# A change to a kernel

A Trainium2 kernel in raw Bass. Each change is traced through the code before it is run; then its result is given, and at the end why.

## The inputs

From the reference program:

~~~python
kernel_name = 'mk_hybrid_d1_jaxref_r8_59cd37'
~~~

The reference program's inputs, by name, type and shape:

~~~text
L0_attn_a_resid: float32 [16, 256, 128]
L0_attn_a_norm_w: float32 [128]
L0_attn_a_skip_w: float32 [256, 128]
L0_attn_a_in_w: float32 [256, 128]
L0_attn_a_conv_w: float32 [256, 1, 4]
L0_attn_a_conv_b: float32 [256]
L0_attn_a_wd1: float32 [64, 256]
L0_attn_a_wd2: float32 [256, 64]
L0_attn_a_wd2_b: float32 [256]
L0_attn_a_wb: float32 [16, 256]
L0_attn_a_wc: float32 [16, 256]
L0_attn_a_A_log: float32 [256, 16]
L0_attn_a_W_D: float32 [256]
L0_attn_a_out_w: float32 [128, 256]
L0_attn_b_W: float32 [400, 128]
L0_ffn_wqkv: float32 [2, 128, 1536]
L0_ffn_q_scale: float32 [2, 64]
L0_ffn_k_scale: float32 [2, 64]
L0_ffn_wo: float32 [2, 512, 128]
L0_ffn_ln_g: float32 [2, 128]
L0_ffn_ln_b: float32 [2, 128]
L0_ffn_w1: float32 [2, 128, 682]
L0_ffn_b1: float32 [2, 682]
L0_ffn_w2: float32 [2, 341, 128]
L0_ffn_b2: float32 [2, 128]
~~~

## The kernel

This version passes the check below. Parts that the changes do not touch are left out, as marked.

~~~python
from contextlib import ExitStack
import concourse.bass as bass
from concourse import mybir
P = 128
F32 = mybir.dt.float32
BF16 = mybir.dt.bfloat16
ALU = mybir.AluOpType
ACT = mybir.ActivationFunctionType
AX = mybir.AxisListType
NSEQ, L, D = 16, 256, 128
T = L // P
E, NS, DD, CONV = 256, 16, 64, 4
EC = E // P
GN = 2
NG = NS // GN
H, DH, W = 8, 64, 64
INNER = H * DH
HID = int(D * 4 * 2 / 3)
HC = (HID + P - 1) // P
HR = [min(P, HID - c * P) for c in range(HC)]
PH, PS = 16, 8
PG = PH // 4
LN_EPS = 1e-5
AHEAD = 2
LN_PARTS = 2
LN_PART = NSEQ // LN_PARTS
CALLS = 2
class Stream:
    def __init__(self, sem, steps):
        self.sem, self.steps = sem, steps
        self.index = {s: n for n, s in enumerate(steps)}
        assert len(self.index) == len(steps)
        self.at = 0
        self.credit = AHEAD * len(steps)
    def __call__(self, i, step):
        return (i + (AHEAD - 1)) * len(self.steps) + (self.index[step] + 1)
    def all(self, i):
        return (i + AHEAD) * len(self.steps)
    def done(self, step):
        assert self.steps[self.at % len(self.steps)] == step, (self.steps[self.at % len(self.steps)], step)
        self.at += 1
        return self.sem, 1
class Stages:
    def __init__(self, new_sem, name, order, stages):
        self.order = order.split()
        self.stage = {s: n for n, st in enumerate(stages) for s in st.split()}
        self.streams = [Stream(new_sem(f"{name}_{n}"), mine) if mine else None for n, mine in
                        enumerate([[s for s in self.order if self.stage[s] == n] for n in range(len(stages))])]
    def at(self, i, step):
        stream = self.streams[self.stage[step]]
        return stream.sem, stream(i, step)
    def done(self, step):
        return self.streams[self.stage[step]].done(step)
def run_windows(eng, stages, step, count):
    n = 1 + max(stages.stage.values())
    def window(k, parity, live):
        for s in stages.order:
            lag = stages.stage[s]
            if lag in live:
                step(s, k - lag, (parity - lag) % 2)
    odd = (count - n + 1) % 2
    for k in range(1, n + odd):
        window(k, k % 2, range(min(k, n)))
    with eng.Fori(0, (count - n + 1) // 2) as p:
        for b in range(2):
            window(2 * p + (n + odd + b), (n + odd + b) % 2, range(n))
    for k in range(count + 1, count + n):
        window(k, k % 2, range(k - count, n))
F_STAGES = [
# ... lines 70 to 74 left out
F_ORDER = {
# ... lines 76 to 81 left out
P_STAGES = [
# ... lines 83 to 89 left out
P_ORDER = {
# ... lines 91 to 93 left out
    "pe": "bc00 s00 OT0 bc01 s01 OT1 bc02 s02 xT bc03 g s03 bc10 pT00 s10 o00 pT01 s11 o01 pT02 hgT bc11 s12 pT03 v "
        "bc12 s13 o02 o03 pT10 bc13 q0 pT11 o10 q1 pT12 o11 k0 pT13 o12 k1 o13",
    "act": "e00 ab00 e01 ab01 e02 xTe p00 ab02 abs e03 ab03 p01 exp ln ab10 p02 e10 ab11 p03 e11 ab12 e12 p10 "
        "ab13 p11 e13 qc0 p12 qc1 p13",
    "pool": "x"}
M_STAGES = [
    "sq me rr xr xT xTe xe skip gate xs u bc ue hi r1 mid mid2 lo z abs exp ln pos delta xx dx",
    "bc0 a0 c0 bx0 h0 hc0 y0 bc1 a1 c1 bx1 h1 hc1 y1 bc2 a2 c2 bx2 h2 hc2 y2 bc3 a3 c3 bx3 h3 hc3 y3 bc4 "
    "a4 c4 bx4 h4 hc4 y4 bc5 a5 c5 bx5 h5 hc5 y5 bc6 a6 c6 bx6 h6 hc6 y6 bc7 a7 c7 bx7 h7 hc7 y7",
    "ys yg out x"]
M_ORDER = {
    "dve": "ys bx0 xr h0 bx1 yg h1 bx2 x h2 bx3 h3 bx4 h4 bx5 ue h5 bx6 h6 bx7 hi h7 pos r1 mid2 delta mid lo",
    "pe": "bc0 bc1 xT bc2 xe bc3 out skip y0 bc4 u bc5 y1 bc6 y2 z y3 bc7 bc y4 y5 y6 y7",
    "act": "sq a0 c0 a1 c1 xTe a2 c2 a3 xs gate c3 a4 c4 a5 a6 c5 abs exp c6 a7 ln c7",
    "pool": "me rr hc0 hc1 hc2 hc3 hc4 hc5 hc6 xx hc7 dx"}
def run_layers(eng, stages, step, count):
    n = 1 + max(stages.stage.values())
    assert n == 3 and count % 2 == 0
    def window(k, parity, live, layer_of):
        for s in stages.order:
            lag = stages.stage[s]
            if lag in live:
                layer = layer_of(lag)
                step(s, layer, k - lag - layer * count, (parity - lag) % 2)
    for k in (1, 2):
        window(k, k % 2, range(k), lambda lag: 0)
    for layer in range(2):
        with eng.Fori(0, (count - 2) // 2) as p:
            for b in (1, 0):
                window(2 * p + (layer * count + 4 - b), b, range(n), lambda lag: layer)
        if layer == 0:
            for k in (count + 1, count + 2):
                window(k, k % 2, range(n), lambda lag: int(k - lag > count))
    for k in (2 * count + 1, 2 * count + 2):
        window(k, k % 2, range(k - 2 * count, n), lambda lag: 1)
def build(nc, ins, out):
    with ExitStack() as ctx:
        def sb(name, shape, dt=F32):
            return ctx.enter_context(nc.sbuf_tensor(name, shape, dt))
        m_ctx = ExitStack()
        def m_sb(name, shape, dt=F32):
            return m_ctx.enter_context(nc.sbuf_tensor(name, shape, dt))
        def sem(name):
            return ctx.enter_context(nc.semaphore(name))
        bank = [ctx.enter_context(nc.psum_tensor(f"bank{n}", [P, 512], F32)) for n in range(2)]
        pair = [ctx.enter_context(nc.psum_tensor(f"pair{n}", [P, 1024], F32)) for n in range(3)]
        X = sb("X", [P, NSEQ, L])
        Z = sb("Z", [P, NSEQ, L])
        ident = sb("ident", [P, P])
        identb = sb("identb", [P, P], BF16)
        sel = sb("sel", [96, 32, P], BF16)
# ... lines 145 to 159 left out
        const_set = sem("const_set")
        stored = sem("stored")
        consts = [(ident[:], "ident"), (identb[:], "identb"), (sel[:], "sel"), (band[:], "band"), (tri[:], "tri"),
                  (shift[:], "shift"), (carry[:], "carry")]
        mw = dict(
            in_w=sb("m_in_w", [P, E]), skip_w=sb("m_skip_w", [P, E]), wd1=sb("m_wd1", [P, EC, DD]),
            wbc=sb("m_wbc", [P, EC, 2 * NS]), wd2=sb("m_wd2", [DD, E]), out_w=sb("m_out_w", [P, EC, D]),
            norm_w=sb("m_norm_w", [P, 1]), conv_b=sb("m_conv_b", [P, EC]),
            wd2_b=sb("m_wd2_b", [P, EC]), A_log=sb("m_A_log", [P, EC, NS]), W_D=sb("m_W_D", [P, EC]))
        consts += [(t[:], "m_" + n) for n, t in mw.items()]
        m_A = sb("m_A", [P, EC, NS])
        m_a = sb("m_a", [P, 2, GN, EC, L])
        pe_m, act_m, dve_m, pool_m = (Stages(sem, "m_" + e, M_ORDER[e], M_STAGES) for e in ("pe", "act", "dve", "pool"))
        ln_stats, ln_z = sem("ln_stats"), sem("ln_z")
        ln_moments, ln_var, ln_centred, ln_rstd = (sem("ln_" + n) for n in ("moments", "var", "centred", "rstd"))
# ... lines 175 to 198 left out
        m_inc = m_sb("m_inc", [P, CONV, E])
        m_xT = m_sb("m_xT", [P, CONV - 1 + L])
        m_sq = m_sb("m_sq", [P, T, P])
        m_ss = m_sb("m_ss", [P, T])
        m_rr = m_sb("m_rr", [P, T])
        m_xr = m_sb("m_xr", [P, T, P])
        m_xs = m_sb("m_xs", [P, 2, EC, L])
        m_gate = m_sb("m_gate", [P, 2, EC, L])
        m_u = m_sb("m_u", [DD, L])
        m_r = m_sb("m_r", [32, 2, L])
        m_mid = m_sb("m_mid", [32, L], BF16)
        m_bc = m_sb("m_bc", [96, 2, L], BF16)
        m_t = m_sb("m_t", [P, 3, EC, L])
        m_pos = m_sb("m_pos", [P, EC, L])
        m_delta = m_sb("m_delta", [P, 2, EC, L])
        m_dx = m_sb("m_dx", [P, 2, EC, L])
        m_xx = m_sb("m_xx", [P, 2, L])
        m_bx = m_sb("m_bx", [P, 2, GN, EC, L])
        m_h = m_sb("m_h", [P, 2, GN, EC, L])
        m_c = m_sb("m_c", [P, 2, GN, L])
        m_hc = m_sb("m_hc", [P, 2, GN, EC, L])
        m_y = m_sb("m_y", [P, EC, L])
        m_yg = m_sb("m_yg", [P, EC, L])
        m_ctx.close()
# ... lines 223 to 268 left out
        def credit(eng, *streams):
            for s in streams:
                for t in s.streams if isinstance(s, Stages) else [s]:
                    if t:
                        eng.sem_inc(t.sem, t.credit)
        def half(t, k):
            return t[:, 512 * k:512 * k + 512]
        m_xe_ps = half(pair[0], 0).rearrange("p (c l) -> p c l", c=EC)
        m_sk_ps = half(pair[0], 1).rearrange("p (c l) -> p c l", c=EC)
        m_xT_ps = bank[0][:, 0:L]
        m_u_ps = bank[0][0:DD, 0:L]
        m_bc_ps = bank[0][0:2 * NS, L:2 * L]
        m_y_ps = bank[1][:].rearrange("p (c l) -> p c l", c=EC)
        def m_bcast(g, k):
            return half(pair[1 + g % 2], k).rearrange("p (n l) -> p n l", n=GN)
        def seq(t, i):
            return t[:, i - 1, :]
        def tiles(ap):
            return ap.rearrange("p (t d) -> p t d", t=T)
        def m_before(stages, i, step, g, back):
            return stages.at(i if g >= back else i - 1, f"{step}{(g - back) % NG}")
        M_LAST = NG - 1
        def m_pe(pe, s, i, b):
            k, g = s.rstrip("0123456789"), int("0" + s[len(s.rstrip("0123456789")):])
            if s == "xT":
                pe.wait_ge(*dve_m.at(i, "xr"))
                pe.wait_ge(*dve_m.at(i - 1, "lo"))
                for t in range(T):
                    mm = nc.tensor.transpose(m_xT_ps[:, t * P:t * P + P], m_xr[:, t, :], ident[:])
            elif s == "xe" or s == "skip":
                pe.wait_ge(*act_m.at(i, "xTe"))
                if s == "xe":
                    pe.wait_ge(const_set, 15)
                    pe.wait_ge(*dve_m.at(i - 1, "pos"))
                    for c in range(EC):
                        for j in range(CONV):
                            mm = nc.tensor.matmul(m_xe_ps[:, c, :], m_inc[:, j, c * P:c * P + P], m_xT[:, j:j + L],
                                                  start=j == 0, stop=j == CONV - 1)
                else:
                    pe.wait_ge(*act_m.at(i - 1, "gate"))
                    for c in range(EC):
                        mm = nc.tensor.matmul(m_sk_ps[:, c, :], mw["skip_w"][:, c * P:c * P + P], m_xT[:, CONV - 1:],
                                              start=True, stop=True)
            elif s == "u" or s == "bc":
                pe.wait_ge(*act_m.at(i, "xs"))
                o, w = (m_u_ps, mw["wd1"]) if s == "u" else (m_bc_ps, mw["wbc"])
                for c in range(EC):
                    mm = nc.tensor.matmul(o, w[:, c, :], m_xs[:, b, c, :], start=c == 0, stop=c == EC - 1)
            elif s == "z":
                pe.wait_ge(*dve_m.at(i, "ue"))
                pe.wait_ge(*act_m.at(i, "xs"))
                for c in range(EC):
                    mm = nc.tensor.matmul(m_xe_ps[:, c, :], mw["wd2"][:, c * P:c * P + P], m_u[:], start=True, stop=True)
            elif k == "bc":
                pe.wait_ge(*dve_m.at(i, "lo"))
                pe.wait_ge(*m_before(dve_m, i, "bx", g, 2))
                pe.wait_ge(*m_before(act_m, i, "c", g, 2))
                for c in range(2):
                    for n in range(GN):
                        mm = nc.tensor.matmul(m_bcast(g, c)[:, n, :], sel[:, c * NS + g * GN + n, :], m_bc[:, b, :],
                                              start=True, stop=True)
            elif k == "y":
                pe.wait_ge(*pool_m.at(i, f"hc{g}"))
                if g == 0:
                    pe.wait_ge(*dve_m.at(i - 1, "x"))
                for n in range(GN):
                    mm = nc.tensor.matmul(bank[1][:], ident[:], m_hc[:, g % 2, n].rearrange("p c l -> p (c l)"),
                                          start=g == 0 and n == 0, stop=g == NG - 1 and n == GN - 1)
            elif s == "out":
                pe.wait_ge(*dve_m.at(i, "yg"))
                for t in range(T):
                    for c in range(EC):
                        mm = nc.tensor.matmul(bank[1][:, t * P:t * P + P], m_yg[:, c, t * P:t * P + P],
                                              mw["out_w"][:, c, :], start=c == 0, stop=c == EC - 1)
            mm.then_inc(*pe_m.done(s))
        def m_act(act, s, i, b, z_at):
            k, g = s.rstrip("0123456789"), int("0" + s[len(s.rstrip("0123456789")):])
            if s == "sq":
                act.wait_ge(*pool_m.at(i - 1, "me"))
                for t in range(T):
                    op = nc.scalar.activation(m_sq[:, t, :], tiles(seq(Z, z_at))[:, t, :], ACT.Square,
                                              accum_out=m_ss[:, t:t + 1])
            elif s == "xTe":
                act.wait_ge(*pe_m.at(i, "xT"))
                act.wait_ge(*pe_m.at(i - 1, "skip"))
                op = nc.scalar.activation(m_xT[:, CONV - 1:], m_xT_ps, ACT.Copy, scale=mw["norm_w"][:])
            elif s == "gate":
                act.wait_ge(*pe_m.at(i, "skip"))
                act.wait_ge(*dve_m.at(i - 2, "yg"))
                op = nc.scalar.activation(m_gate[:, b], m_sk_ps, ACT.Silu)
                nc.scalar.preload_act_table_set("natural_log_exp_and_others")
            elif s == "xs":
                act.wait_ge(*pe_m.at(i, "xe"))
                act.wait_ge(*dve_m.at(i - 2, "ys"))
                for c in range(EC):
                    op = nc.scalar.activation(m_xs[:, b, c, :], m_xe_ps[:, c, :], ACT.Silu, bias=mw["conv_b"][:, c:c + 1])
            elif s == "abs":
                act.wait_ge(*pe_m.at(i, "z"))
                for c in range(EC):
                    op = nc.scalar.activation(m_t[:, 0, c, :], m_xe_ps[:, c, :], ACT.Abs, bias=mw["wd2_b"][:, c:c + 1])
            elif s == "exp":
                act.wait_ge(*act_m.at(i, "abs"))
                op = nc.scalar.activation(m_t[:, 1], m_t[:, 0], ACT.Exp, scale=-1.0)
            elif s == "ln":
                act.wait_ge(*act_m.at(i, "exp"))
                act.wait_ge(*dve_m.at(i - 1, "delta"))
                op = nc.scalar.activation(m_t[:, 2], m_t[:, 1], ACT.Ln, bias=ones[:, 0:1])
            elif k == "a":
                act.wait_ge(const_set, 14)
                act.wait_ge(*dve_m.at(i, "delta"))
                act.wait_ge(*m_before(dve_m, i, "h", g, 2))
                for n in range(GN):
                    for c in range(EC):
                        op = nc.scalar.activation(m_a[:, g % 2, n, c, 1:L], m_delta[:, b, c, 1:L], ACT.Exp,
                                                  scale=m_A[:, c, g * GN + n:g * GN + n + 1])
            elif k == "c":
                act.wait_ge(*pe_m.at(i, f"bc{g}"))
                act.wait_ge(*m_before(pool_m, i, "hc", g, 2))
                op = nc.scalar.activation(m_c[:, g % 2], m_bcast(g, 1), ACT.Copy)
            op.then_inc(*act_m.done(s))
        def m_dve(dve, s, i, b, z_at):
            k, g = s.rstrip("0123456789"), int("0" + s[len(s.rstrip("0123456789")):])
            if s == "xr":
                dve.wait_ge(*pool_m.at(i, "rr"))
                dve.wait_ge(*pe_m.at(i - 1, "xT"))
                for t in range(T):
                    op = nc.vector.tensor_scalar(m_xr[:, t, :], tiles(seq(Z, z_at))[:, t, :], m_rr[:, t:t + 1],
                                                 float(D) ** 0.5, ALU.mult, ALU.mult)
            elif s == "ue":
                dve.wait_ge(*pe_m.at(i, "u"))
                dve.wait_ge(*pe_m.at(i - 1, "z"))
                op = nc.vector.tensor_copy(m_u[:], m_u_ps)
            elif s == "hi":
                dve.wait_ge(*pe_m.at(i, "bc"))
                dve.wait_ge(*pe_m.at(i - 2, f"bc{M_LAST}"))
                op = nc.vector.tensor_copy(m_bc[0:32, b], m_bc_ps)
            elif s == "r1":
                dve.wait_ge(*dve_m.at(i, "hi"))
                op = nc.vector.tensor_tensor(m_r[:, 0], m_bc_ps, m_bc[0:32, b], ALU.subtract)
            elif s == "mid":
                dve.wait_ge(*dve_m.at(i, "r1"))
                op = nc.vector.tensor_copy(m_mid[:], m_r[:, 0])
            elif s == "mid2":
                dve.wait_ge(*dve_m.at(i, "r1"))
                op = nc.vector.tensor_copy(m_bc[32:64, b], m_r[:, 0])
            elif s == "lo":
                dve.wait_ge(*dve_m.at(i, "mid"))
                op = nc.vector.tensor_tensor(m_bc[64:96, b], m_r[:, 0], m_mid[:], ALU.subtract)
            elif s == "pos":
                dve.wait_ge(*act_m.at(i, "abs"))
                for c in range(EC):
                    op = nc.vector.tensor_scalar(m_pos[:, c, :], m_xe_ps[:, c, :], mw["wd2_b"][:, c:c + 1], 0.0,
                                                 ALU.add, ALU.max)
            elif s == "delta":
                dve.wait_ge(*dve_m.at(i, "pos"))
                dve.wait_ge(*act_m.at(i, "ln"))
                dve.wait_ge(*act_m.at(i - 2, f"a{M_LAST}"))
                op = nc.vector.tensor_tensor(m_delta[:, b], m_pos[:], m_t[:, 2], ALU.add)
            elif k == "bx":
                dve.wait_ge(*pe_m.at(i, f"bc{g}"))
                dve.wait_ge(*pool_m.at(i, "dx"))
                dve.wait_ge(*m_before(dve_m, i, "h", g, 2))
                op = nc.vector.tensor_tensor(m_bx[:, g % 2], m_dx[:, b].unsqueeze(1).broadcast_to([P, GN, EC, L]),
                                             m_bcast(g, 0).unsqueeze(2).broadcast_to([P, GN, EC, L]), ALU.mult)
            elif k == "h":
                dve.wait_ge(*dve_m.at(i, f"bx{g}"))
                dve.wait_ge(*act_m.at(i, f"a{g}"))
                dve.wait_ge(*m_before(pool_m, i, "hc", g, 2))
                flat = "p n c l -> p (n c l)"
                op = nc.vector.tensor_tensor_scan(m_h[:, g % 2].rearrange(flat), m_a[:, g % 2].rearrange(flat),
                                                  m_bx[:, g % 2].rearrange(flat), 0.0, ALU.mult, ALU.add)
            elif s == "ys":
                dve.wait_ge(*pe_m.at(i, f"y{M_LAST}"))
                for c in range(EC):
                    op = nc.vector.scalar_tensor_tensor(out=m_y[:, c, :], in0=m_xs[:, b, c, :], scalar=mw["W_D"][:, c:c + 1],
                                                        in1=m_y_ps[:, c, :], op0=ALU.mult, op1=ALU.add)
            elif s == "yg":
                dve.wait_ge(*dve_m.at(i, "ys"))
                dve.wait_ge(*pe_m.at(i - 1, "out"))
                op = nc.vector.tensor_tensor(m_yg[:], m_y[:], m_gate[:, b], ALU.mult)
            elif s == "x":
                dve.wait_ge(*pe_m.at(i, "out"))
                dve.wait_ge(*pool_m.at(i, "xx"))
                op = nc.vector.tensor_tensor(seq(X, z_at), m_xx[:, b], bank[1][:, 0:L], ALU.add)
            op.then_inc(*dve_m.done(s))
        def m_pool(pool, s, i, b, z_at):
            k, g = s.rstrip("0123456789"), int("0" + s[len(s.rstrip("0123456789")):])
            if s == "me":
                pool.wait_ge(*act_m.at(i, "sq"))
                pool.wait_ge(*dve_m.at(i - 1, "xr"))
                op = nc.gpsimd.tensor_tensor(m_rr[:], m_ss[:], eps_sum[:], ALU.add)
            elif s == "rr":
                pool.wait_ge(*pool_m.at(i, "me"))
                op = nc.gpsimd.tensor_tensor(m_rr[:], m_rr[:], mhalf[:, 0:T], ALU.pow)
            elif s == "xx":
                pool.wait_ge(*dve_m.at(i - 2, "x"))
                op = nc.gpsimd.tensor_tensor(m_xx[:, b], seq(X, z_at), seq(Z, z_at), ALU.add)
            elif s == "dx":
                pool.wait_ge(*dve_m.at(i, "delta"))
                pool.wait_ge(*dve_m.at(i - 2, f"bx{M_LAST}"))
                op = nc.gpsimd.tensor_tensor(m_dx[:, b], m_delta[:, b], m_xs[:, b], ALU.mult)
            elif k == "hc":
                pool.wait_ge(*dve_m.at(i, f"h{g}"))
                pool.wait_ge(*act_m.at(i, f"c{g}"))
                pool.wait_ge(*m_before(pe_m, i, "y", g, 2))
                for n in range(GN):
                    op = nc.gpsimd.tensor_tensor(m_hc[:, g % 2, n], m_h[:, g % 2, n],
                                                 m_c[:, g % 2, n].unsqueeze(1).broadcast_to([P, EC, L]), ALU.mult)
            op.then_inc(*pool_m.done(s))
        def ln_dve(dve, k, ready):
            dve.wait_ge(*ready)
            for i in range(NSEQ):
                for t in range(T):
                    op = nc.vector.bn_stats(lst[:, i, t, :], tiles(X[:, i, :])[:, t, :])
                op.then_inc(ln_stats, 1)
            for half_ in range(LN_PARTS):
                dve.wait_ge(ln_stats, k * NSEQ + (half_ + 1) * LN_PART)
                for i in range(half_ * LN_PART, (half_ + 1) * LN_PART):
                    for t in range(T):
                        op = nc.vector.bn_aggr(lmv[:, i, t, :], lst[:, i, t, :])
                op.then_inc(ln_moments, 1)
            for half_ in range(LN_PARTS):
                q = slice(half_ * LN_PART, (half_ + 1) * LN_PART)
                x, z = (v[:, q, :].rearrange("p i (t d) -> p (i t) d", t=T) for v in (X, Z))
                wide = [P, LN_PART * T, D]
                dve.wait_ge(ln_moments, k * LN_PARTS + half_ + 1)
                nc.vector.tensor_tensor(z, x, lmv[:, q, :, 0].rearrange("p i t -> p (i t)").unsqueeze(2)
                                        .broadcast_to(wide), ALU.subtract).then_inc(ln_centred, 1)
                dve.wait_ge(ln_centred, k * LN_PARTS + half_ + 1)
                dve.wait_ge(ln_rstd, k * LN_PARTS + half_ + 1)
                nc.vector.tensor_tensor(z, z, lrs[:, q, :].rearrange("p i t -> p (i t)").unsqueeze(2)
                                        .broadcast_to(wide), ALU.mult).then_inc(ln_z, LN_PART)
        def ln_pool(pool, k):
            for half_ in range(LN_PARTS):
                q = slice(half_ * LN_PART, (half_ + 1) * LN_PART)
                pool.wait_ge(ln_moments, k * LN_PARTS + half_ + 1)
                nc.gpsimd.tensor_tensor(lve[:, q, :], lmv[:, q, :, 1], eps[:].rearrange("p (i t) -> p i t", t=T),
                                        ALU.add).then_inc(ln_var, 1)
                pool.wait_ge(ln_var, k * LN_PARTS + half_ + 1)
                nc.gpsimd.tensor_tensor(lrs[:, q, :].rearrange("p i t -> p (i t)"),
                                        lve[:, q, :].rearrange("p i t -> p (i t)"),
                                        mhalf[:, 0:LN_PART * T], ALU.pow).then_inc(ln_rstd, 1)
        QK = pair[0][:].rearrange("p (x h d) -> p (x h) d", x=2, h=H)
        SC = pair[1][:].rearrange("p (j k) -> p j k", j=4)
        PT_PS = half(pair[2], 0)
        O_PS = half(pair[2], 1)
        KEYS = [(0, P), (P - W, L)]
        def slot(h):
            return (h % 2) * 2 + (h // 2) % 2
        def part_before(t, g):
            return (f"{t}{g - 1}" if g else f"{t - 1}1", 0) if (t, g) != (0, 0) else ("11", 1)
        def f_pe(pe, s, i, b, n):
# ... lines 521 to 526 left out
            elif k == "qk":
                t, = a
                pe.wait_ge(*dve_f.at(i, "hT"))
                pe.wait_ge(*(dve_f.at(i, "kn0") if t else dve_f.at(i - 1, "kn1")))
                if t == 0:
                    pe.wait_ge(f_first_loaded, 16 * len(f_first) * n)
# ... lines 533 to 542 left out
            elif k == "T":
                t, x = a
                pe.wait_ge(*dve_f.at(i, f"qs{t}"))
                pe.wait_ge(*act_f.at(i, "ve1" if (t, x) == (0, 0) else f"Te{t}0" if x else "Te01"))
                for c in range(4):
                    h = x * H + 2 * c
# ... lines 549 to 564 left out
            elif k == "pT":
# ... lines 566 to 569 left out
                else:
                    n, back = part_before(t, g)
                    pe.wait_ge(*(dve_f.at(i - back, f"pe{n}1") if n[0] == "1" else act_f.at(i - back, f"pe{n}0")))
                for j in range(4):
                    mm = nc.tensor.transpose(PT_PS[:, j * P:j * P + P], f_p[:, t, j, y * P:y * P + P], ident[:])
# ... lines 575 to 585 left out
            elif k == "oT":
                t, = a
                pe.wait_ge(*dve_f.at(i, f"on{t}1"))
                pe.wait_ge(*(act_f.at(i, "oe0") if t else dve_f.at(i - 1, "z2")))
                for c in range(4):
                    mm = nc.tensor.transpose(bank[1][:, c * P:c * P + P],
# ... lines 592 to 623 left out
        def f_act(act, s, i, b):
            k, a = s.rstrip("0123456789"), [int(x) for x in s[len(s.rstrip("0123456789")):]]
            if k == "sq":
                t, = a
                act.wait_ge(*pe_f.at(i, f"qk{t}"))
                act.wait_ge(*(dve_f.at(i, "ss0") if t else dve_f.at(i - 1, "ss1")))
                op = nc.scalar.activation(f_sq[:], pair[0][:], ACT.Square)
            elif k == "ve":
# ... lines 632 to 635 left out
            elif k == "Te":
# ... lines 637 to 639 left out
                T_PS = bank[0][:].rearrange("p (c k) -> p c k", c=4)
# ... lines 641 to 647 left out
            elif k == "p":
                t, g = a
                k0, k1 = KEYS[t]
                act.wait_ge(*dve_f.at(i, f"nm{t}{g}"))
                act.wait_ge(*(pe_f.at(i, f"pT{t}0{t}") if g else pe_f.at(i - 1, f"pT{t}1{t}")))
                for j in range(4):
                    op = nc.scalar.activation(f_p[:, t, j, k0:k1], SC[:, j, k0:k1], ACT.Exp, bias=f_nm[:, g, j:j + 1])
# ... lines 655 to 813 left out
        def p_head(g, j):
            return 4 * g + j
        def p_place(g, j):
            return 2 * (g // 2) + j % 2, 2 * (g % 2) + j // 2
        OT_PS = bank[1][:].rearrange("p (g q) -> p g q", g=PG)
        O_HEADS = bank[0][:].rearrange("p (h d) -> p h d", h=PH)
        def p_before(stages, i, step, t, g, back):
            n = PG * t + g - back
            return stages.at(i if n >= 0 else i - 1, f"{step}{n % (T * PG) // PG}{n % PG}")
        P_LAST = f"{T - 1}{PG - 1}"
        def p_pe(pe, s, i, b):
# ... lines 825 to 887 left out
            elif k == "OT":
                t, = a
                pe.wait_ge(*dve_p.at(i, "ot1"))
                pe.wait_ge(*(dve_p.at(i, "y0") if t else dve_p.at(i, "ot0")))
                for g in range(PG):
                    mm = nc.tensor.transpose(bank[0][:, g * P:g * P + P], p_oT[:, t, g, :], ident[:])
            mm.then_inc(*pe_p.done(s))
        def p_act(act, s, i, b):
            k, a = s.rstrip("0123456789"), [int(x) for x in s[len(s.rstrip("0123456789")):]]
            if s == "xTe":
                act.wait_ge(*pe_p.at(i, "xT"))
                act.wait_ge(*pe_p.at(i - 1, "v"))
                act.wait_ge(*pe_p.at(i - 1, "k1"))
# ... lines 901 to 904 left out
            elif s == "exp":
                act.wait_ge(*act_p.at(i, "abs"))
                op = nc.scalar.activation(p_t[:, 1], p_t[:, 0], ACT.Exp, scale=-1.0)
            elif s == "ln":
                act.wait_ge(*act_p.at(i, "exp"))
                act.wait_ge(*dve_p.at(i - 1, "lg"))
                op = nc.scalar.activation(p_t[:, 2], p_t[:, 1], ACT.Ln, bias=ones[0:PH, 0:1])
# ... lines 912 to 919 left out
            elif k == "e":
                t, g = a
                n = P * (t + 1)
                act.wait_ge(*pe_p.at(i, f"bc{t}{g}"))
                act.wait_ge(*dve_p.at(i, "he"))
                act.wait_ge(*p_before(dve_p, i, "u", t, g, 2))
# ... lines 926 to 945 left out
        def p_dve(dve, s, i, b, z_at):
            k, a = s.rstrip("0123456789"), [int(x) for x in s[len(s.rstrip("0123456789")):]]
            if s == "zc":
                dve.wait_ge(ln_z, 3 * NSEQ)
                dve.wait_ge(*pe_p.at(i - 1, "xT"))
                op = nc.vector.tensor_scalar(p_zc[:], seq(Z, z_at), 1.0, None, ALU.mult)
            elif s == "min":
                dve.wait_ge(*act_p.at(i, "abs"))
                dve.wait_ge(*dve_p.at(i - 1, "hg"))
                op = nc.vector.tensor_scalar(p_t[:, 3], bank[0][0:PH, 0:L], 0.0, None, ALU.min)
            elif s == "lg":
                dve.wait_ge(*act_p.at(i, "ln"))
                dve.wait_ge(*dve_p.at(i, "min"))
                op = nc.vector.tensor_tensor(p_t[:, 4], p_t[:, 3], p_t[:, 2], ALU.subtract)
# ... lines 960 to 966 left out
            elif s == "hi":
                dve.wait_ge(*dve_p.at(i, "hg"))
                dve.wait_ge(*pe_p.at(i - 2, "bc" + P_LAST))
                op = nc.vector.tensor_copy(p_g3[0:PH, b], p_hg[:])
            elif s == "r1":
                dve.wait_ge(*dve_p.at(i, "hi"))
                op = nc.vector.tensor_tensor(p_t[:, 4], p_hg[:], p_g3[0:PH, b], ALU.subtract)
            elif s == "mid":
                dve.wait_ge(*dve_p.at(i, "r1"))
                op = nc.vector.tensor_copy(p_mid[:], p_t[:, 4])
            elif s == "mid2":
                dve.wait_ge(*dve_p.at(i, "r1"))
                op = nc.vector.tensor_copy(p_g3[32:32 + PH, b], p_t[:, 4])
            elif s == "lo":
                dve.wait_ge(*dve_p.at(i, "mid"))
                op = nc.vector.tensor_tensor(p_g3[64:64 + PH, b], p_t[:, 4], p_mid[:], ALU.subtract)
            elif s == "he":
# ... lines 984 to 1036 left out
        def p_pool(pool, s, i, b, x_at):
            pool.wait_ge(*dve_p.at(i, "y1"))
            nc.gpsimd.tensor_tensor(seq(X, x_at), seq(X, x_at), p_y[:].rearrange("p t h d -> p (t h d)"),
                                    ALU.add).then_inc(*pool_p.done(s))
        block = ctx.enter_context(nc.Block())
        @block.sync
# ... lines 1043 to 1065 left out
        NC = len(consts)
        @block.tensor
        def _(pe):
            credit(pe, pe_m, pe_f, pe_p)
            pe.wait_ge(loaded, 16 * NC)
            run_windows(pe, pe_m, lambda s, i, b: m_pe(pe, s, i, b), NSEQ)
            for call in range(CALLS):
                if call:
                    run_windows(pe, pe_p, lambda s, i, b: p_pe(pe, s, i, b), NSEQ)
                run_layers(pe, pe_f, lambda s, layer, at, b: f_pe(pe, s, (2 * call + layer) * NSEQ + at, b,
                                                                  2 * call + layer + 1), NSEQ)
        @block.scalar
        def _(act):
            credit(act, act_m, act_f, act_p)
            act.wait_ge(loaded, 16 * NC)
            act.wait_ge(const_set, 12)
            nc.scalar.activation(m_A[:], mw["A_log"][:], ACT.Exp).then_inc(const_set, 1)
            act.wait_ge(ln_z, NSEQ)
            run_windows(act, act_m, lambda s, i, b: m_act(act, s, i, b, i), NSEQ)
            for call in range(CALLS):
                if call:
                    act.wait_ge(zeroed, 4)
                    nc.scalar.preload_act_table_set("natural_log_exp_and_others")
                    run_windows(act, act_p, lambda s, i, b: p_act(act, s, i, b), NSEQ)
                act.wait_ge(zeroed, 6 if call else 2)
                run_layers(act, act_f, lambda s, layer, at, b: f_act(act, s, (2 * call + layer) * NSEQ + at, b), NSEQ)
        @block.vector
        def _(dve):
            credit(dve, dve_m, dve_f, dve_p)
            ln_dve(dve, 0, (x_loaded, 16 * NSEQ))
            dve.wait_ge(loaded, 16 * NC)
            dve.wait_ge(const_set, 13)
            nc.vector.tensor_scalar(m_A[:], m_A[:], -1.0, None, ALU.mult).then_inc(const_set, 1)
            nc.vector.tensor_tensor(m_inc[:], m_taps[:], mw["in_w"][:].unsqueeze(1).broadcast_to([P, CONV, E]),
                                    ALU.mult).then_inc(const_set, 1)
            run_windows(dve, dve_m, lambda s, i, b: m_dve(dve, s, i, b, i), NSEQ)
            ln_dve(dve, 1, dve_m.at(NSEQ, "x"))
            for call in range(CALLS):
                if call:
                    run_windows(dve, dve_p, lambda s, i, b: p_dve(dve, s, i, b, i), NSEQ)
                    ln_dve(dve, 3, pool_p.at(NSEQ, "x"))
                dve.wait_ge(ln_z, (2 + 2 * call) * NSEQ)
# ... lines 1108 to 1110 left out
                for half_ in range(LN_PARTS):
                    q = slice(half_ * LN_PART, (half_ + 1) * LN_PART)
                    nc.vector.tensor_tensor(X[:, q, :], X[:, q, :], Z[:, q, :], ALU.add).then_inc(x_done, LN_PART)
                if call == 0:
                    ln_dve(dve, 2, (x_done, NSEQ))
        @block.gpsimd
        def _(pool):
            credit(pool, pool_m, pool_f, pool_p)
            nc.gpsimd.memset(ones[:], 1.0).then_inc(const_set, 1)
            nc.gpsimd.memset(mhalf[:], -0.5).then_inc(const_set, 1)
            nc.gpsimd.memset(m_xT[:, 0:CONV - 1], 0.0).then_inc(const_set, 1)
            nc.gpsimd.memset(m_a[:, :, :, :, 0:1], 0.0).then_inc(const_set, 1)
            nc.gpsimd.memset(f_hT[:, 0:1], 0.0).then_inc(const_set, 1)
            nc.gpsimd.memset(f_v[:, :, :, :, DH:DH + 1].rearrange("p b t h d -> p (b t) h d"), 1.0).then_inc(const_set, 1)
            nc.gpsimd.memset(f_p[:], 0.0).then_inc(const_set, 1)
            nc.gpsimd.memset(p_v[:, :, :, :, 0:PS + 1].rearrange("p b t h d -> p (b t) h d"), 1.0).then_inc(const_set, 1)
            nc.gpsimd.memset(p_v[:, :, :, :, PS + 1:].rearrange("p b t h d -> p (b t) h d"), 0.0).then_inc(const_set, 1)
            nc.gpsimd.memset(p_g3[:], 0.0).then_inc(const_set, 1)
            nc.gpsimd.memset(eps[:], LN_EPS).then_inc(const_set, 1)
            nc.gpsimd.memset(eps_sum[:], LN_EPS * D).then_inc(const_set, 1)
            pool.wait_ge(const_set, 12)
            ln_pool(pool, 0)
            run_windows(pool, pool_m, lambda s, i, b: m_pool(pool, s, i, b, i), NSEQ)
            ln_pool(pool, 1)
            for call in range(CALLS):
                if call:
                    run_windows(pool, pool_p, lambda s, i, b: p_pool(pool, s, i, b, i), NSEQ)
                    ln_pool(pool, 3)
                pool.wait_ge(*(pool_p.at(NSEQ, "x") if call else dve_m.at(NSEQ, "x")))
                for b in range(2):
                    nc.gpsimd.memset(f_qT[:, b], 0.0).then_inc(zeroed, 1)
# ... lines 1142 to 1150 left out
    sel = np.zeros((96, 32, P), np.float32)
# ... lines 1152 to 1175 left out
def lay_out(np, a):
    def chunks(w):
        return w.reshape(-1, P, w.shape[-1]).transpose(1, 0, 2)
    def col(v):
        return v.reshape(-1, P).T
    m, f = "L0_attn_a_", "L0_ffn_"
    out = {"x": a[m + "resid"]}
    out["m_in_w"] = a[m + "in_w"].T
    out["m_skip_w"] = a[m + "skip_w"].T
    out["m_wd1"] = chunks(a[m + "wd1"].T)
    out["m_wbc"] = chunks(np.concatenate([a[m + "wb"], a[m + "wc"]], 0).T)
    out["m_wd2"] = a[m + "wd2"].T
    out["m_out_w"] = chunks(a[m + "out_w"].T)
    out["m_norm_w"] = a[m + "norm_w"][:, None]
    out["m_taps"] = np.broadcast_to(a[m + "conv_w"][:, 0, :].T[None], (P, CONV, E))
    out["m_conv_b"] = col(a[m + "conv_b"])
    out["m_wd2_b"] = col(a[m + "wd2_b"])
    out["m_A_log"] = chunks(a[m + "A_log"])
    out["m_W_D"] = col(a[m + "W_D"])
    w = a["L0_attn_b_W"]
    qk = np.zeros((P, 2, PG, P), w.dtype)
    for x in range(2):
        for h in range(PH):
# ... lines 1199 to 1217 left out
def kernel(**inputs):
# ... lines 1219 to 1226 left out
    for name, v in arrays.items():
        v = np.ascontiguousarray(v)
        feeds[f"in_{name}"] = v
        ins[name] = nc.dram_tensor(f"in_{name}", v.shape, mb.dt.from_np(v.dtype), kind="ExternalInput").ap()
    out = nc.dram_tensor("out_x", (NSEQ, L, D), F32, kind="ExternalOutput").ap()
# ... lines 1232 to 1235 left out
~~~

## The check

Each version is built for the chip and then run in the instruction-level simulator with its race detector on. The run must end, and the outputs must be finite and agree with the reference within bounds. A version can fail by a data race, a semaphore race, a deadlock, NaN or inf, wrong values, a read of memory that it has not written, or a refusal by the build. The simulator fills memory that was never written with NaN and refuses most reads of bytes that still belong to an earlier tile.

## Change 1, to the kernel above

~~~diff
--- before.py
+++ after.py
@@ -97,14 +97,14 @@
         "ab13 p11 e13 qc0 p12 qc1 p13",
     "pool": "x"}
 M_STAGES = [
-    "sq me rr xr xT xTe xe skip gate xs u bc ue hi r1 mid mid2 lo z abs exp ln pos delta xx dx",
-    "bc0 a0 c0 bx0 h0 hc0 y0 bc1 a1 c1 bx1 h1 hc1 y1 bc2 a2 c2 bx2 h2 hc2 y2 bc3 a3 c3 bx3 h3 hc3 y3 bc4 "
-    "a4 c4 bx4 h4 hc4 y4 bc5 a5 c5 bx5 h5 hc5 y5 bc6 a6 c6 bx6 h6 hc6 y6 bc7 a7 c7 bx7 h7 hc7 y7",
+    "sq me rr xr xT xTe xe xs skip gate u bc ue hi r1 mid2 mid lo z abs exp ln delta xx dx",
+    "bB0 bC0 a0 c0 bx0 h0 hc0 y0 bB1 bC1 a1 c1 bx1 h1 hc1 y1 bB2 bC2 a2 c2 bx2 h2 hc2 y2 bB3 bC3 a3 c3 bx3 h3 hc3 y3 "
+    "bB4 bC4 a4 c4 bx4 h4 hc4 y4 bB5 bC5 a5 c5 bx5 h5 hc5 y5 bB6 bC6 a6 c6 bx6 h6 hc6 y6 bB7 bC7 a7 c7 bx7 h7 hc7 y7",
     "ys yg out x"]
 M_ORDER = {
-    "dve": "ys bx0 xr h0 bx1 yg h1 bx2 x h2 bx3 h3 bx4 h4 bx5 ue h5 bx6 h6 bx7 hi h7 pos r1 mid2 delta mid lo",
-    "pe": "bc0 bc1 xT bc2 xe bc3 out skip y0 bc4 u bc5 y1 bc6 y2 z y3 bc7 bc y4 y5 y6 y7",
-    "act": "sq a0 c0 a1 c1 xTe a2 c2 a3 xs gate c3 a4 c4 a5 a6 c5 abs exp c6 a7 ln c7",
+    "dve": "ys bx0 xr h0 bx1 yg h1 bx2 x h2 bx3 h3 bx4 h4 bx5 ue h5 bx6 h6 r1 bx7 h7 lo delta",
+    "pe": "bB0 bC0 bB1 xT bC1 bB2 xe bC2 bB3 out y0 skip bC3 bB4 u bc bC4 bB5 y1 bC5 bB6 y2 z y3 bC6 bB7 bC7 y4 y5 y6 y7",
+    "act": "sq a0 c0 a1 c1 xTe a2 c2 a3 xs gate c3 a4 c4 hi a5 a6 c5 abs exp c6 mid2 mid a7 ln c7",
     "pool": "me rr hc0 hc1 hc2 hc3 hc4 hc5 hc6 xx hc7 dx"}
 def run_layers(eng, stages, step, count):
     n = 1 + max(stages.stage.values())
@@ -163,9 +163,9 @@
                   (shift[:], "shift"), (carry[:], "carry")]
         mw = dict(
             in_w=sb("m_in_w", [P, E]), skip_w=sb("m_skip_w", [P, E]), wd1=sb("m_wd1", [P, EC, DD]),
-            wbc=sb("m_wbc", [P, EC, 2 * NS]), wd2=sb("m_wd2", [DD, E]), out_w=sb("m_out_w", [P, EC, D]),
+            wbc=sb("m_wbc", [P, EC, 2 * NS]), wd2=sb("m_wd2", [DD + 1, E]), out_w=sb("m_out_w", [P, EC, D]),
             norm_w=sb("m_norm_w", [P, 1]), conv_b=sb("m_conv_b", [P, EC]),
-            wd2_b=sb("m_wd2_b", [P, EC]), A_log=sb("m_A_log", [P, EC, NS]), W_D=sb("m_W_D", [P, EC]))
+            A_log=sb("m_A_log", [P, EC, NS]), W_D=sb("m_W_D", [P, EC]))
         consts += [(t[:], "m_" + n) for n, t in mw.items()]
         m_A = sb("m_A", [P, EC, NS])
         m_a = sb("m_a", [P, 2, GN, EC, L])
@@ -204,16 +204,14 @@
         m_xr = m_sb("m_xr", [P, T, P])
         m_xs = m_sb("m_xs", [P, 2, EC, L])
         m_gate = m_sb("m_gate", [P, 2, EC, L])
-        m_u = m_sb("m_u", [DD, L])
-        m_r = m_sb("m_r", [32, 2, L])
-        m_mid = m_sb("m_mid", [32, L], BF16)
+        m_u = m_sb("m_u", [DD + 1, L])
+        m_r = m_sb("m_r", [96, L])
+        m_mid = m_sb("m_mid", [96, L], BF16)
         m_bc = m_sb("m_bc", [96, 2, L], BF16)
         m_t = m_sb("m_t", [P, 3, EC, L])
-        m_pos = m_sb("m_pos", [P, EC, L])
         m_delta = m_sb("m_delta", [P, 2, EC, L])
         m_dx = m_sb("m_dx", [P, 2, EC, L])
         m_xx = m_sb("m_xx", [P, 2, L])
-        m_bx = m_sb("m_bx", [P, 2, GN, EC, L])
         m_h = m_sb("m_h", [P, 2, GN, EC, L])
         m_c = m_sb("m_c", [P, 2, GN, L])
         m_hc = m_sb("m_hc", [P, 2, GN, EC, L])
@@ -273,14 +271,14 @@
                         eng.sem_inc(t.sem, t.credit)
         def half(t, k):
             return t[:, 512 * k:512 * k + 512]
-        m_xe_ps = half(pair[0], 0).rearrange("p (c l) -> p c l", c=EC)
-        m_sk_ps = half(pair[0], 1).rearrange("p (c l) -> p c l", c=EC)
+        m_x_ps = half(pair[0], 0).rearrange("p (c l) -> p c l", c=EC)
         m_xT_ps = bank[0][:, 0:L]
         m_u_ps = bank[0][0:DD, 0:L]
-        m_bc_ps = bank[0][0:2 * NS, L:2 * L]
+        m_bc_ps = bank[0][64:96, L:2 * L]
         m_y_ps = bank[1][:].rearrange("p (c l) -> p c l", c=EC)
+        m_bx_ps = pair[2][:].rearrange("p (n c l) -> p n c l", n=GN, c=EC)
         def m_bcast(g, k):
-            return half(pair[1 + g % 2], k).rearrange("p (n l) -> p n l", n=GN)
+            return (half(pair[0], 1) if k else half(pair[1], g % 2)).rearrange("p (n l) -> p n l", n=GN)
         def seq(t, i):
             return t[:, i - 1, :]
         def tiles(ap):
@@ -295,38 +293,37 @@
                 pe.wait_ge(*dve_m.at(i - 1, "lo"))
                 for t in range(T):
                     mm = nc.tensor.transpose(m_xT_ps[:, t * P:t * P + P], m_xr[:, t, :], ident[:])
-            elif s == "xe" or s == "skip":
+            elif s == "xe":
                 pe.wait_ge(*act_m.at(i, "xTe"))
-                if s == "xe":
-                    pe.wait_ge(const_set, 15)
-                    pe.wait_ge(*dve_m.at(i - 1, "pos"))
-                    for c in range(EC):
-                        for j in range(CONV):
-                            mm = nc.tensor.matmul(m_xe_ps[:, c, :], m_inc[:, j, c * P:c * P + P], m_xT[:, j:j + L],
-                                                  start=j == 0, stop=j == CONV - 1)
-                else:
-                    pe.wait_ge(*act_m.at(i - 1, "gate"))
-                    for c in range(EC):
-                        mm = nc.tensor.matmul(m_sk_ps[:, c, :], mw["skip_w"][:, c * P:c * P + P], m_xT[:, CONV - 1:],
-                                              start=True, stop=True)
+                pe.wait_ge(const_set, 15)
+                pe.wait_ge(*dve_m.at(i - 1, "delta"))
+                for c in range(EC):
+                    for j in range(CONV):
+                        mm = nc.tensor.matmul(m_x_ps[:, c, :], m_inc[:, j, c * P:c * P + P], m_xT[:, j:j + L],
+                                              start=j == 0, stop=j == CONV - 1)
+            elif s == "skip":
+                pe.wait_ge(*act_m.at(i, "xs"))
+                for c in range(EC):
+                    mm = nc.tensor.matmul(m_x_ps[:, c, :], mw["skip_w"][:, c * P:c * P + P], m_xT[:, CONV - 1:],
+                                          start=True, stop=True)
             elif s == "u" or s == "bc":
                 pe.wait_ge(*act_m.at(i, "xs"))
                 o, w = (m_u_ps, mw["wd1"]) if s == "u" else (m_bc_ps, mw["wbc"])
                 for c in range(EC):
                     mm = nc.tensor.matmul(o, w[:, c, :], m_xs[:, b, c, :], start=c == 0, stop=c == EC - 1)
             elif s == "z":
+                pe.wait_ge(const_set, 16)
                 pe.wait_ge(*dve_m.at(i, "ue"))
-                pe.wait_ge(*act_m.at(i, "xs"))
+                pe.wait_ge(*act_m.at(i, "gate"))
                 for c in range(EC):
-                    mm = nc.tensor.matmul(m_xe_ps[:, c, :], mw["wd2"][:, c * P:c * P + P], m_u[:], start=True, stop=True)
-            elif k == "bc":
+                    mm = nc.tensor.matmul(m_x_ps[:, c, :], mw["wd2"][:, c * P:c * P + P], m_u[:], start=True, stop=True)
+            elif k == "bB" or k == "bC":
                 pe.wait_ge(*dve_m.at(i, "lo"))
-                pe.wait_ge(*m_before(dve_m, i, "bx", g, 2))
-                pe.wait_ge(*m_before(act_m, i, "c", g, 2))
-                for c in range(2):
-                    for n in range(GN):
-                        mm = nc.tensor.matmul(m_bcast(g, c)[:, n, :], sel[:, c * NS + g * GN + n, :], m_bc[:, b, :],
-                                              start=True, stop=True)
+                pe.wait_ge(*(m_before(dve_m, i, "bx", g, 2) if k == "bB" else m_before(act_m, i, "c", g, 1)))
+                c = "BC".index(k[1])
+                for n in range(GN):
+                    mm = nc.tensor.matmul(m_bcast(g, c)[:, n, :], sel[:, c * NS + g * GN + n, :], m_bc[:, b, :],
+                                          start=True, stop=True)
             elif k == "y":
                 pe.wait_ge(*pool_m.at(i, f"hc{g}"))
                 if g == 0:
@@ -355,17 +352,27 @@
             elif s == "gate":
                 act.wait_ge(*pe_m.at(i, "skip"))
                 act.wait_ge(*dve_m.at(i - 2, "yg"))
-                op = nc.scalar.activation(m_gate[:, b], m_sk_ps, ACT.Silu)
+                op = nc.scalar.activation(m_gate[:, b], m_x_ps, ACT.Silu)
                 nc.scalar.preload_act_table_set("natural_log_exp_and_others")
             elif s == "xs":
                 act.wait_ge(*pe_m.at(i, "xe"))
                 act.wait_ge(*dve_m.at(i - 2, "ys"))
                 for c in range(EC):
-                    op = nc.scalar.activation(m_xs[:, b, c, :], m_xe_ps[:, c, :], ACT.Silu, bias=mw["conv_b"][:, c:c + 1])
+                    op = nc.scalar.activation(m_xs[:, b, c, :], m_x_ps[:, c, :], ACT.Silu, bias=mw["conv_b"][:, c:c + 1])
+            elif s == "hi":
+                act.wait_ge(*pe_m.at(i, "bc"))
+                act.wait_ge(*pe_m.at(i - 2, f"bB{M_LAST}"))
+                act.wait_ge(*pe_m.at(i - 2, f"bC{M_LAST}"))
+                op = nc.scalar.activation(m_bc[64:96, b], m_bc_ps, ACT.Copy)
+            elif s == "mid2":
+                act.wait_ge(*dve_m.at(i, "r1"))
+                op = nc.scalar.activation(m_bc[32:64, b], m_r[64:96], ACT.Copy)
+            elif s == "mid":
+                act.wait_ge(*dve_m.at(i - 1, "lo"))
+                op = nc.scalar.activation(m_mid[64:96], m_r[64:96], ACT.Copy)
             elif s == "abs":
                 act.wait_ge(*pe_m.at(i, "z"))
-                for c in range(EC):
-                    op = nc.scalar.activation(m_t[:, 0, c, :], m_xe_ps[:, c, :], ACT.Abs, bias=mw["wd2_b"][:, c:c + 1])
+                op = nc.scalar.activation(m_t[:, 0], m_x_ps, ACT.Abs)
             elif s == "exp":
                 act.wait_ge(*act_m.at(i, "abs"))
                 op = nc.scalar.activation(m_t[:, 1], m_t[:, 0], ACT.Exp, scale=-1.0)
@@ -382,7 +389,7 @@
                         op = nc.scalar.activation(m_a[:, g % 2, n, c, 1:L], m_delta[:, b, c, 1:L], ACT.Exp,
                                                   scale=m_A[:, c, g * GN + n:g * GN + n + 1])
             elif k == "c":
-                act.wait_ge(*pe_m.at(i, f"bc{g}"))
+                act.wait_ge(*pe_m.at(i, f"bC{g}"))
                 act.wait_ge(*m_before(pool_m, i, "hc", g, 2))
                 op = nc.scalar.activation(m_c[:, g % 2], m_bcast(g, 1), ACT.Copy)
             op.then_inc(*act_m.done(s))
@@ -397,38 +404,25 @@
             elif s == "ue":
                 dve.wait_ge(*pe_m.at(i, "u"))
                 dve.wait_ge(*pe_m.at(i - 1, "z"))
-                op = nc.vector.tensor_copy(m_u[:], m_u_ps)
-            elif s == "hi":
-                dve.wait_ge(*pe_m.at(i, "bc"))
-                dve.wait_ge(*pe_m.at(i - 2, f"bc{M_LAST}"))
-                op = nc.vector.tensor_copy(m_bc[0:32, b], m_bc_ps)
+                op = nc.vector.tensor_copy(m_u[0:DD], m_u_ps)
             elif s == "r1":
-                dve.wait_ge(*dve_m.at(i, "hi"))
-                op = nc.vector.tensor_tensor(m_r[:, 0], m_bc_ps, m_bc[0:32, b], ALU.subtract)
-            elif s == "mid":
-                dve.wait_ge(*dve_m.at(i, "r1"))
-                op = nc.vector.tensor_copy(m_mid[:], m_r[:, 0])
-            elif s == "mid2":
-                dve.wait_ge(*dve_m.at(i, "r1"))
-                op = nc.vector.tensor_copy(m_bc[32:64, b], m_r[:, 0])
+                dve.wait_ge(*act_m.at(i, "hi"))
+                dve.wait_ge(*act_m.at(i - 1, "mid"))
+                op = nc.vector.tensor_tensor(m_r[64:96], m_bc_ps, m_bc[64:96, b], ALU.subtract)
             elif s == "lo":
-                dve.wait_ge(*dve_m.at(i, "mid"))
-                op = nc.vector.tensor_tensor(m_bc[64:96, b], m_r[:, 0], m_mid[:], ALU.subtract)
-            elif s == "pos":
-                dve.wait_ge(*act_m.at(i, "abs"))
-                for c in range(EC):
-                    op = nc.vector.tensor_scalar(m_pos[:, c, :], m_xe_ps[:, c, :], mw["wd2_b"][:, c:c + 1], 0.0,
-                                                 ALU.add, ALU.max)
+                dve.wait_ge(*act_m.at(i, "mid2"))
+                dve.wait_ge(*act_m.at(i, "mid"))
+                op = nc.vector.tensor_tensor(m_bc[0:32, b], m_r[64:96], m_mid[64:96], ALU.subtract)
             elif s == "delta":
-                dve.wait_ge(*dve_m.at(i, "pos"))
                 dve.wait_ge(*act_m.at(i, "ln"))
                 dve.wait_ge(*act_m.at(i - 2, f"a{M_LAST}"))
-                op = nc.vector.tensor_tensor(m_delta[:, b], m_pos[:], m_t[:, 2], ALU.add)
+                op = nc.vector.scalar_tensor_tensor(out=m_delta[:, b], in0=m_x_ps, scalar=0.0, in1=m_t[:, 2],
+                                                    op0=ALU.max, op1=ALU.add)
             elif k == "bx":
-                dve.wait_ge(*pe_m.at(i, f"bc{g}"))
+                dve.wait_ge(*pe_m.at(i, f"bB{g}"))
                 dve.wait_ge(*pool_m.at(i, "dx"))
-                dve.wait_ge(*m_before(dve_m, i, "h", g, 2))
-                op = nc.vector.tensor_tensor(m_bx[:, g % 2], m_dx[:, b].unsqueeze(1).broadcast_to([P, GN, EC, L]),
+                dve.wait_ge(*m_before(dve_m, i, "h", g, 1))
+                op = nc.vector.tensor_tensor(m_bx_ps, m_dx[:, b].unsqueeze(1).broadcast_to([P, GN, EC, L]),
                                              m_bcast(g, 0).unsqueeze(2).broadcast_to([P, GN, EC, L]), ALU.mult)
             elif k == "h":
                 dve.wait_ge(*dve_m.at(i, f"bx{g}"))
@@ -436,7 +430,7 @@
                 dve.wait_ge(*m_before(pool_m, i, "hc", g, 2))
                 flat = "p n c l -> p (n c l)"
                 op = nc.vector.tensor_tensor_scan(m_h[:, g % 2].rearrange(flat), m_a[:, g % 2].rearrange(flat),
-                                                  m_bx[:, g % 2].rearrange(flat), 0.0, ALU.mult, ALU.add)
+                                                  pair[2][:], 0.0, ALU.mult, ALU.add)
             elif s == "ys":
                 dve.wait_ge(*pe_m.at(i, f"y{M_LAST}"))
                 for c in range(EC):
@@ -1098,6 +1092,7 @@
             nc.vector.tensor_scalar(m_A[:], m_A[:], -1.0, None, ALU.mult).then_inc(const_set, 1)
             nc.vector.tensor_tensor(m_inc[:], m_taps[:], mw["in_w"][:].unsqueeze(1).broadcast_to([P, CONV, E]),
                                     ALU.mult).then_inc(const_set, 1)
+            nc.vector.memset(m_u[DD:DD + 1, :], 1.0).then_inc(const_set, 1)
             run_windows(dve, dve_m, lambda s, i, b: m_dve(dve, s, i, b, i), NSEQ)
             ln_dve(dve, 1, dve_m.at(NSEQ, "x"))
             for call in range(CALLS):
@@ -1184,12 +1179,11 @@
     out["m_skip_w"] = a[m + "skip_w"].T
     out["m_wd1"] = chunks(a[m + "wd1"].T)
     out["m_wbc"] = chunks(np.concatenate([a[m + "wb"], a[m + "wc"]], 0).T)
-    out["m_wd2"] = a[m + "wd2"].T
+    out["m_wd2"] = np.concatenate([a[m + "wd2"].T, a[m + "wd2_b"][None]], 0)
     out["m_out_w"] = chunks(a[m + "out_w"].T)
     out["m_norm_w"] = a[m + "norm_w"][:, None]
     out["m_taps"] = np.broadcast_to(a[m + "conv_w"][:, 0, :].T[None], (P, CONV, E))
     out["m_conv_b"] = col(a[m + "conv_b"])
-    out["m_wd2_b"] = col(a[m + "wd2_b"])
     out["m_A_log"] = chunks(a[m + "A_log"])
     out["m_W_D"] = col(a[m + "W_D"])
     w = a["L0_attn_b_W"]
~~~

### Trace

**1. Hunks in order.**
- `M_STAGES`/`M_ORDER`: `bc{g}` splits into `bB{g}`, `bC{g}`; `pos` goes; `hi`, `mid2`, `mid` move from DVE to ACT; PE `bc` moves up behind `u`.
- `mw`: `wd2` becomes [65, 256]; `wd2_b` goes.
- `m_sb`: `m_u` [65, L]; `m_r`, `m_mid` 96 partitions; `m_pos`, `m_bx` go.
- PSUM: `m_x_ps` = pair[0] half 0 (xe, skip, z); `m_bc_ps` = bank[0] partitions 64:96, columns 256:512; `m_bx_ps` = pair[2]; B in pair[1] half `g % 2`; C in pair[0] half 1, one slot.
- `m_pe`, `m_act`, `m_dve`: new waits and operands for these.
- DVE memset of `m_u[64:65]`, `const_set` value 16.
- `lay_out`: the bias becomes row 64 of `m_wd2`.

**2. Window model.** In window k, stage-0 steps run for i = k, stage 1 for k-1, stage 2 for k-2. Each engine runs its order once per window. Semaphore values follow from `index`, so they track the new orders.

**3. Deadlock within one window?** Same-window edges, run by hand:
- PE bB0, bC0, bB1 wait on the previous window (`lo`, bx6, c7, bx7).
- ACT sq, a0, c0; DVE ys, bx0, xr (pool rr), h0, bx1.
- PE xT, bC1 (c0), bB2 (bx0); ACT a1, c1, xTe; PE xe, bC2, bB3 (bx1), out (yg), y0 (hc0, and `x` of the previous window).
- ACT a2 (h0), c2 (hc0), a3 (h1), xs; PE skip, bC3 (c2), bB4 (bx2), u, bc.
- ACT gate, c3; PE bC4, bB5 (bx3); ACT a4 (h2), c4 (hc2), hi.
- Pool hc2 waits on y0, hc3 on y1; PE y1 follows bB5; bC5 (c4), bB6 (bx4), y2.
- DVE h4 (hc2), bx5, ue, h5 (a5, hc3); PE z (ue, gate), y3; ACT a6 (h4), c5 (bC5, hc3), abs, exp.
- PE bC6 (c5), bB7 (bx5); ACT c6 waits on hc4, which needs h4, c4 and y2, all earlier.
- DVE bx6, h6, r1 (hi); ACT mid2, mid, a7 (h5), ln; PE bC7 (c6); ACT c7 waits on hc5, which needs y3.
- DVE bx7, h7, lo, delta; pool hc6 (y4), hc7 (y5), dx.

Every edge points forward, so the window completes. Window 1 has only stage 0 and meets its i-1 waits from the credit; windows 17 and 18 only drop steps.

**4. `const_set`.** Pool gives 12, ACT 13, DVE 14, 15 and now 16. DVE increments arrive in its FIFO order. `z` waits for 16, the memset of `m_u[64]`. `ue` writes only `m_u[0:DD]`, so the ones row stays. `xe` at 15 still means `m_inc`. `NC` is `len(consts)` and shrinks with `mw`; the load loop is left out.

**5. `m_x_ps`, one bank, three uses.**
- xe(i) waits on `delta(i-1)`, the last DVE reader, which itself waited on `ln(i-1)`, after `abs`.
- skip waits on xs(i); gate waits on skip; z waits on gate(i); abs waits on z.
- delta waits on ln(i), behind exp and abs, so ACT and DVE never read the bank together.
- Accumulation: c = 0 finishes its four matmuls before c = 1 sets `start`. Only bits are cleared.

The chain is complete.

**6. Numbers.** z = wd2ᵀ·u + bias·1 with K = 65. `abs` needs no bias. delta = max(z, 0) + ln(1 + exp(-|z|)), the same softplus. delta has one PSUM tensor input.

**7. Three-part `m_bc`.** Rows 64:96 hold hi, 32:64 mid, 0:32 lo. `sel` is built in left-out lines. A split into hi + mid + lo is summed unweighted over the three blocks, so block order does not matter. Writers:
- hi waits on `bB7`, `bC7` of i-2, the last readers of slot b.
- mid2 waits on r1(i), which waits on hi(i).
- lo waits on mid2 and mid; bB and bC wait on lo(i).
- `mid` has no wait on r1(i) of its own. It follows mid2 on ACT's FIFO, whose wait covers r1(i). Its overwrite of `m_mid` waits on lo(i-1).
- r1(i) overwrites `m_r`: it waits on mid(i-1), and through hi(i), bc(i), xT(i) it follows lo(i-1).

r1 and lo start their SBUF inputs at partition 64, one quadrant. The 32-partition matmul output at 64 is an allowed column tile. The earlier code already shifted partitions on DVE; mid2 does it on ACT (64 to 32), both quadrant starts. The Trainium skill does not say more on that.

**8. C slot, B slots, pair[2].**
- bC{g} waits on c{g-1} (back 1, g = 0 gives c7 of i-1); c{g} waits on bC{g}.
- bB{g} waits on bx{g-2}, the reader of half `g % 2`.
- bx{g} writes pair[2] after h{g-1}; h{g} waits on bx{g}. Only DVE touches it, in fp32, 1024 columns. bx and h each take one PSUM tensor input.

All closed by these waits.

**9. bank[0]: can two engines meet?** Users: xT writes [0:128, 0:256]; u writes [0:64, 0:256]; bc writes [64:96, 256:512]; xTe, ue, hi and r1 read.
- u and bc wait on xs(i), after xTe(i) on ACT.
- `bc` now follows `u` directly and waits only on xs(i). `ue` waits only on u(i) and z(i-1). So ue's read is not ordered against bc's write, nor against hi's read.
- Before the change bc came after z, which waits on ue. That ordering is gone.
- ue covers quadrants 0 and 1; bc and hi cover quadrant 2. The Trainium skill, "PSUM — Partial Sum Buffer", states that different quadrants of one bank may be accessed at once, and measured them clean. bc's `start` clears bits only in quadrant 2. No bytes overlap.
- xT(i+1) writes all quadrants. It waits on lo(i), which follows r1 and ue on DVE and hi through r1.
- hi (ACT) and r1 (DVE) share quadrant 2, but r1 waits on hi.

The same-bank overlap exists, and it is legal by the quadrant rule.

**10. Remaining buffers.**
- `m_t[:, 0]`: abs(i) follows z(i), gate(i), and exp(i-1) earlier on ACT.
- `m_t[:, 2]`: ln waits on delta(i-1).
- `m_delta` slot b: dx(i-2) read it; bx0(i-2) waited on that dx, earlier on DVE.
- `m_xT`: xTe waits on skip(i-1), after xe(i-1) in PE order.
- bank[1]: y0 waits on `x(i-1)`; waits unchanged.
- The m phase's own SBUF shrinks, as `m_bx` and `m_pos` go. Later phases alias these bytes, and their allocations and handover waits are partly left out. The last m steps are still `out` and `x`.

**11. Weighing.** No deadlock cycle, uninitialised read or wrong value follows from the printed lines. The riskiest new access is bc's write and hi's read of bank[0] beside ue's unordered read. The line that closes it is `m_bc_ps = bank[0][64:96, L:2 * L]`, a different quadrant from `m_u_ps`. A detector working per whole bank would report a race there. A build refusal of the partition shift or of the PSUM scan operand ranks next. The version is forecast to pass.

Verdict before the run: it passes the check (chance of passing: 66 in 100).

### Result

The version passed the check.

## Why change 1 passed

A near version failed with a data race:

~~~text
PsumBankConflict: PSUM bank conflict (core 0): DVE READ(bank0) and the earlier PE WRITE(bank0) both use PSUM bank 0, partitions 0-31, and nothing orders them: the earlier instruction is PE instruction #16 and engine DVE is only synchronized with PE instructions through #14.
Prior Instruction I-196 :  PE Matmult out=[dt.float32@bank0_set+256:[[512, 32], [1, 256]]] in=[dt.float32@m_xs_set+768:[[1024, 128], [1, 256]], dt.float32@m_wbc_set+32:[[64, 128], [1, 32]]] start_tensor_calc=False stop_tensor_calc=True tile_size=(128, 32) tile_position=(0, 0)  update:S[m_pe_0]++1
[cut]
~~~

From that version to this one:

~~~diff
--- before.py
+++ after.py
@@ -206,6 +206,6 @@
         m_gate = m_sb("m_gate", [P, 2, EC, L])
         m_u = m_sb("m_u", [DD + 1, L])
-        m_r = m_sb("m_r", [32, L])
-        m_mid = m_sb("m_mid", [32, L], BF16)
+        m_r = m_sb("m_r", [96, L])
+        m_mid = m_sb("m_mid", [96, L], BF16)
         m_bc = m_sb("m_bc", [96, 2, L], BF16)
         m_t = m_sb("m_t", [P, 3, EC, L])
@@ -275,5 +275,5 @@
         m_xT_ps = bank[0][:, 0:L]
         m_u_ps = bank[0][0:DD, 0:L]
-        m_bc_ps = bank[0][0:2 * NS, L:2 * L]
+        m_bc_ps = bank[0][64:96, L:2 * L]
         m_y_ps = bank[1][:].rearrange("p (c l) -> p c l", c=EC)
         m_bx_ps = pair[2][:].rearrange("p (n c l) -> p n c l", n=GN, c=EC)
@@ -364,11 +364,11 @@
                 act.wait_ge(*pe_m.at(i - 2, f"bB{M_LAST}"))
                 act.wait_ge(*pe_m.at(i - 2, f"bC{M_LAST}"))
-                op = nc.scalar.activation(m_bc[0:32, b], m_bc_ps, ACT.Copy)
+                op = nc.scalar.activation(m_bc[64:96, b], m_bc_ps, ACT.Copy)
             elif s == "mid2":
                 act.wait_ge(*dve_m.at(i, "r1"))
-                op = nc.scalar.activation(m_bc[32:64, b], m_r[:], ACT.Copy)
+                op = nc.scalar.activation(m_bc[32:64, b], m_r[64:96], ACT.Copy)
             elif s == "mid":
                 act.wait_ge(*dve_m.at(i - 1, "lo"))
-                op = nc.scalar.activation(m_mid[:], m_r[:], ACT.Copy)
+                op = nc.scalar.activation(m_mid[64:96], m_r[64:96], ACT.Copy)
             elif s == "abs":
                 act.wait_ge(*pe_m.at(i, "z"))
@@ -409,9 +409,9 @@
                 dve.wait_ge(*act_m.at(i, "hi"))
                 dve.wait_ge(*act_m.at(i - 1, "mid"))
-                op = nc.vector.tensor_tensor(m_r[:], m_bc_ps, m_bc[0:32, b], ALU.subtract)
+                op = nc.vector.tensor_tensor(m_r[64:96], m_bc_ps, m_bc[64:96, b], ALU.subtract)
             elif s == "lo":
                 dve.wait_ge(*act_m.at(i, "mid2"))
                 dve.wait_ge(*act_m.at(i, "mid"))
-                op = nc.vector.tensor_tensor(m_bc[64:96, b], m_r[:], m_mid[:], ALU.subtract)
+                op = nc.vector.tensor_tensor(m_bc[0:32, b], m_r[64:96], m_mid[64:96], ALU.subtract)
             elif s == "delta":
                 dve.wait_ge(*act_m.at(i, "ln"))
~~~

The weakest place is bank[0]. In the new PE order `u bc`, step `bc` waits only on `xs`, and `ue` waits only on `u` and the previous `z`. In window 1 nothing orders the VectorE read of `m_u_ps` against the `bc` write or the `hi` read. From window 2 on, `bx5` stands before `ue` on DVE and waits on `bB5`, which PE issues after `bc`, so only the `hi` read stays unordered. In the earlier kernel `bc` stood behind `z`, which waits on `ue`.

The line `m_bc_ps = bank[0][64:96, L:2 * L]` keeps it right: `m_u_ps` covers partitions 0 to 63, `m_bc_ps` 64 to 95. The rule comes from the Trainium skill, "PSUM — Partial Sum Buffer": two engines collide on one bank and quadrant even at disjoint columns, and different quadrants run clean. The message agrees, naming "partitions 0-31".

The near version had `bank[0][0:2 * NS, L:2 * L]`. I-196 is the second `bc` matmul of the first sequence: output offset 256, `m_wbc` offset 32 (c = 1), `m_xs` offset 768 (b = 1, c = 1). The PE count in window 1 is xT 2, xe 8, skip 2, u 2, so #14 ends `u` and #16 ends `bc`. The reader is cut from the message. It is likely `ue`, since `r1` follows `bc` through `hi`. The chip: not run.

The trace in hindsight. Step 9 decided it: it found the unordered `ue` against `bc` and `hi`, and closed it by quadrant. Its "not ordered against bc's write" is true of window 1 alone: in windows 2 to 16 the wait of `bx5` on `bB5` puts `ue` behind `bc`.

Step 3 is false in "`x` of the previous window". In window k, `y0` runs for k-1 and waits on `x` of k-2, which is stage 2 and runs in the same window. No cycle follows, since `x` needs `out` and `bx2`, neither of which depends on `y0`.

Step 7's "summed unweighted" guessed at the left-out `sel`. Steps 4 and 10 rested on the left-out load loop and handover waits.

The pass settles, for the build and the simulator, the block order, the partition shift in `mid2`, the PSUM scan operand, and that the conflict check is not per whole bank.

To carry over. When a change moves a matmul earlier in the PE order, list the waits it used to inherit from the steps it passed, and compare its PSUM output with every other engine's unordered access by bank and 32-partition quadrant, not by columns.
